# A change to a kernel

A Trainium2 kernel in raw Bass. Each change is traced through the code before it is run; then its result is given, and at the end why.

## The inputs

The reference program's inputs, by name, type and shape:

~~~text
r_dense: float32 [2048, 13]
r_sparse_idx: int32 [2048, 26]
L0_rec_emb_tables: float32 [26, 12500, 64]
L0_rec_dw1: float32 [13, 64]
L0_rec_db1: float32 [64]
L0_rec_dw2: float32 [64, 64]
L0_rec_db2: float32 [64]
L0_rec_ow1: float32 [2079, 512]
L0_rec_ob1: float32 [512]
L0_rec_ow2: float32 [512, 256]
L0_rec_ob2: float32 [256]
L0_rec_ow3: float32 [256, 128]
L0_rec_ob3: float32 [128]
L0_rec_ow4: float32 [128, 1]
L0_rec_ob4: float32 [1]
~~~

## The kernel

This version passes the check below. Parts that the changes do not touch are left out, as marked.

~~~python
from contextlib import ExitStack
import numpy as np
import concourse.bass as bass
from concourse import mybir
F32 = mybir.dt.float32
I32 = mybir.dt.int32
U8 = mybir.dt.uint8
U32 = mybir.dt.uint32
ALU = mybir.AluOpType
ACT = mybir.ActivationFunctionType
P = 128
GROUPS = [(0, 4), (4, 8), (8, 12), (12, 13)]
BATCHES = [(0, 4), (4, 8), (8, 12), (12, 14), (14, 15), (15, 16)]
LAST = BATCHES[-1][0]
# ... lines 15 to 38 left out
):
    ND, B = dense_t.shape
    D = dw1.shape[1]
    H1, H2, H3 = ow1.shape[1], ow2.shape[1], ow3.shape[1]
    TILES = B // P
    NF = idx.shape[2]
    NP = NF // 2
    SLOTS = NF + 1
    NDELTA = (SLOTS - 1) // 2
    NPAIR = SLOTS * NDELTA
    QUAD = 32
    PC = 3
    PR = ow1_pairs.shape[0] // PC
    M1, M2 = H1 // P, H2 // P
    CHUNK = 512
    RING = 4
    NG = len(GROUPS)
# ... lines 56 to 62 stand in the diff
        def sb(name, shape, dt=F32):
            return ctx.enter_context(nc.sbuf_tensor(name, shape, dt))
        def psum(name, shape):
# ... lines 66 to 73 stand in the diff
        wrap = sb("wrap", [P, TILES, NF])
        idx_f = sb("idx_f", [P, TILES, NF])
        rows = sb("rows", [P, TILES, NF], U32)
        emb = sb("emb", [P, RING, NP, 2 * D])
        own = sb("own", [P, len(OWN), 2 * D])
        own_raw = sb("own_raw", [1, len(OWN) * P], I32)
        own_f = sb("own_f", [1, len(OWN) * P])
# ... lines 81 to 87 stand in the diff
        dense_sb = sb("dense_sb", [ND, B])
        dense_h = sb("dense_h", [D, B])
        dense_e = sb("dense_e", [D, B])
        dw1_sb = sb("dw1_sb", [ND, D])
        dw2_sb = sb("dw2_sb", [D, D])
        w1_sb = sb("w1_sb", [P, NP, H1])
        w1d_sb = sb("w1d_sb", [D, H1])
        w1p_sb = sb("w1p_sb", [PR, PC, H1])
        w2_sb = sb("w2_sb", [P, M1, H2])
        w3_sb = sb("w3_sb", [P, M2, H3])
        w4_sb = sb("w4_sb", [P, 1])
        bias_sb = sb("bias_sb", [P, 6])
        ident_sb = sb("ident_sb", [P, P])
        h1 = [sb(f"h1_{i}", [P, H1]) for i in range(2)]
        h1t = [sb(f"h1t{i}", [P, M1, N]) for i in range(2)]
        h2 = sb("h2", [P, M2, N])
        h3 = sb("h3", [P, N])
        y = sb("y", [1, B])
# ... lines 106 to 110 left out
        w1_in = [sem(f"w1_in{n}") for n in range(NG)]
        w1d_in = sem("w1d_in")
        w1p_in = sem("w1p_in")
        w234_in = sem("w234_in")
        gathered = [[sem(f"gathered{r}_{n}") for n in range(NG)] for r in range(RING)]
        last_gathered = [sem(f"last_gathered{i}") for i in range(2)]
        out_stored = sem("out_stored")
        idx_step = sem("idx_step")
        rows_in = sem("rows_in")
        consts_in = sem("consts_in")
        dense1_done = sem("dense1_done")
        dense2_done = sem("dense2_done")
        dense_h_ready = sem("dense_h_ready")
        dense_e_ready = sem("dense_e_ready")
        transposed = sem("transposed")
        feat_act = sem("feat_act")
        feat_dve = sem("feat_dve")
        dense_slot = sem("dense_slot")
# ... lines 129 to 135 stand in the diff
        pairs_turned = sem("pairs_turned")
        pairs_in = sem("pairs_in")
        l1_done = sem("l1_done")
        h1_ready = sem("h1_ready")
        h1_turned = sem("h1_turned")
        h1t_ready = sem("h1t_ready")
        l2_done = sem("l2_done")
# ... lines 143 to 150 stand in the diff
        last_ext = sem("last_ext")
        last_l1 = sem("last_l1")
        last_h1 = sem("last_h1")
        last_l2 = sem("last_l2")
        last_h2 = [sem(f"last_h2_{k}") for k in range(M2)]
        last_l3 = sem("last_l3")
        last_h3 = sem("last_h3")
        last_l4 = sem("last_l4")
        last_y = sem("last_y")
        own_in = sem("own_in")
        own_step = sem("own_step")
        own_rows = sem("own_rows")
        fetched = [sem(f"fetched{i}") for i in range(len(OWN))]
        w1_dram = ow1[D:D + NP * P, :].rearrange("(k p) n -> p k n", p=P)
        block = ctx.enter_context(nc.Block())
        def end_stage(t):
            if 4 <= t < 12:
                return divmod(t - 4, 4)
            return {12: (2, 0), 13: (2, 2), 14: (3, 2)}.get(t)
        def mid_stages(t):
            return {13: [(2, 1)], 14: [(2, 3), (3, 0), (3, 1)]}.get(t, [])
        def groups(t):
# ... lines 173 to 195 stand in the diff
            return own[:, OWN.index(t), :] if t in OWN and k == NP - 1 else emb[:, t % RING, k, :]
        def landed(t, n):
            a, b = GROUPS[n]
            return 16 * sum(2 * (b - a) - (n == NG - 1 and s in OWN) for s in range(t % RING, t + 1, RING))
        table_bytes = table.rearrange("r d -> (r d)").bitcast(U8)
        def fetch(eng, engine_type, a, b):
            _, at = nc.values_load_multi_w_load_instructions(
                own_at[0:1, a:b], engines=(engine_type,), min_val=0, max_val=(table.shape[0] - 1) * 4 * D,
                skip_runtime_bounds_check_because="DVE has clamped the rows")
            for r in range(a, b):
                eng.dma_start(own[r % P:r % P + 1, r // P, D:2 * D].bitcast(U8),
                              table_bytes[bass.ds(at[r - a], 4 * D)].rearrange("(o d) -> o d", o=1)
                              ).then_inc(fetched[r // P], 16)
        def upper_cols(b):
            return (BATCHES[b][1] - BATCHES[b][0]) * P
        @block.sync
        def _(sp):
            sp.dma_start(first_sb[:], first).then_inc(first_in, 16)
            sp.dma_start(ident_sb[:], ident).then_inc(ident_in, 16)
# ... lines 215 to 218 left out
            sp.dma_start(w1p_sb[:], ow1_pairs.rearrange("(c r) n -> r c n", r=PR)).then_inc(w1p_in, 16)
# ... lines 220 to 223 left out
            sp.dma_start(w3_sb[:], ow3.rearrange("(k p) n -> p k n", p=P)).then_inc(w234_in, 16)
            sp.dma_start(w4_sb[:], ow4).then_inc(w234_in, 16)
            for first_row in range(P, len(SP_OWN) * P, HELD):
                fetch(sp, mybir.EngineType.SP, first_row, first_row + HELD)
            for b, (a, e) in enumerate(BATCHES):
                if a == LAST:
                    sp.wait_ge(last_y, 1)
                else:
                    sp.wait_ge(upper_out, 4 * b + 4)
                sp.dma_start(out[a * P:e * P, :].rearrange("b o -> o b"), y[:, a * P:e * P]).then_inc(out_stored, 16)
            sp.wait_ge(out_stored, 16 * len(BATCHES))
        @block.gpsimd
        def _(pool):
            for t in range(TILES):
                pool.wait_ge(rows_in, min(t, 1) + 1)
                for n, (a, b) in enumerate(GROUPS):
# ... lines 240 to 246 stand in the diff
                        pool.indirect_dma_start(
                            out=pair_of(t, c // 2)[:, c % 2 * D:(c % 2 + 1) * D], out_offset=None, in_=table,
                            in_offset=bass.IndirectOffsetOnAxis(ap=rows[:, t, c:c + 1], axis=0),
                        ).then_inc(last_gathered[(c // 2 - a) // 2] if t == LAST and n == 2 else gathered[t % RING][n], 16)
        @block.vector
        def _(dve):
            step = 0
            last_row = first_sb[:, 2 * NF:2 * NF + 1].bitcast(F32)
            for a, b in ((0, 1), (1, TILES)):
                if a == 0:
                    dve.wait_ge(first_in, 16)
                    r = first_sb[:, NF:2 * NF].rearrange("p (o c) -> p o c", o=1)
                else:
                    dve.wait_ge(idx_in, 16)
                    r = idx_raw[:, a:b, :]
                w, f = wrap[:, a:b, :], idx_f[:, a:b, :]
# ... lines 263 to 269 left out
                                               op0=ALU.min, op1=ALU.add).then_inc(rows_in, 1)
                step += 2
            for i in range(2):
                nc.vector.memset(slots[i][:, :, :, SLOTS:QUAD], 0.0).then_inc(consts_in, 1)
                nc.vector.memset(pairs_b[i][:, NPAIR:NPAIR + 1], 1.0).then_inc(consts_in, 1)
                nc.vector.memset(pairs_b[i][:, NPAIR + 1:PC * PR], 0.0).then_inc(consts_in, 1)
            dve.wait_ge(own_in, 16)
            w, v_rows = own_f[:], table.shape[0] // NF
            nc.vector.tensor_scalar(w, own_raw[:], 0.0, float(V), ALU.is_lt, ALU.mult).then_inc(own_step, 1)
            dve.wait_ge(own_step, 1)
            nc.vector.scalar_tensor_tensor(out=w, in0=own_raw[:], scalar=float(-V), in1=w,
                                           op0=ALU.max, op1=ALU.add).then_inc(own_step, 1)
            dve.wait_ge(own_step, 2)
            nc.vector.tensor_scalar(w, w, float(V - 1), float((NF - 1) * v_rows), ALU.min, ALU.add).then_inc(own_step, 1)
            dve.wait_ge(own_step, 3)
            nc.vector.tensor_scalar(own_at[:], w, float(4 * D), None, ALU.mult).then_inc(own_rows, 1)
# ... lines 286 to 306 stand in the diff
                b = sum(t >= e for _, e in BATCHES)
# ... lines 308 to 330 stand in the diff
                nc.vector.tensor_scalar(h2[:, 1, 0:n], upper_ps(b, 1)[:, 0:n], bias_sb[:, OB2 + 1:OB2 + 2], 0.0,
                                        ALU.add, ALU.max).then_inc(upper_out, 1)
# ... lines 333 to 356 stand in the diff
                nc.vector.tensor_copy(g[:, SLOTS:SLOTS + NDELTA, SLOTS - NDELTA:SLOTS],
                                      g[:, 0:NDELTA, SLOTS - NDELTA:SLOTS]).then_inc(last_ext, 1)
                dve.wait_ge(last_ext, 1)
                flat = g[:].rearrange("p g f -> p (g f)")
                n = NDELTA + 1
                src = bass.AP(tensor=flat.tensor, offset=flat.offset + QUAD + n * (QUAD + 1),
                              ap=[flat.ap[0], [QUAD + 1, SLOTS - n], [QUAD, NDELTA]])
                nc.vector.tensor_copy(pairs_b[LAST % 2][:, n * NDELTA:NPAIR].rearrange("p (s d) -> p s d", d=NDELTA),
                                      src).then_inc(last_high, 1)
            def last_pairs_copy(c):
                dve.wait_ge(pairs_turned, LAST + 1 + c)
                nc.vector.tensor_copy(pairs[LAST % 2][:, c, :], last_turned(c)).then_inc(last_pairs_in[c], 1)
            def last_hidden2():
                dve.wait_ge(last_l2, 2)
                nc.vector.tensor_scalar(h2[:, 1, 0:P], last_ps(1)[:, 0:P], bias_sb[:, OB2 + 1:OB2 + 2], 0.0,
# ... lines 372 to 382 stand in the diff
                if t >= 1:
                    hidden1_turn(t - 1)
                for b, s in mid_stages(t):
                    if s == 1:
# ... lines 387 to 394 stand in the diff
            group_slots(15, 1)
            hidden1_turn(14)
            hidden2(4)
            last_group_slots(3)
            evac_half(3)
# ... lines 400 to 406 stand in the diff
            last_hidden2()
        @block.scalar
        def _(act):
            act.dma_start(bias_sb[:], biases).then_inc(dense_w_in, 16)
            act.dma_start(dense_sb[:], dense_t).then_inc(dense_w_in, 16)
            act.dma_start(dw1_sb[:], dw1).then_inc(dense_w_in, 16)
            act.dma_start(dw2_sb[:], dw2).then_inc(dense_w_in, 16)
            act.dma_start(idx_raw[:], idx).then_inc(idx_in, 16)
            act.wait_ge(dense_w_in, 4 * 16)
# ... lines 416 to 453 stand in the diff
                nc.scalar.copy(g[:, SLOTS:SLOTS + NDELTA, SLOTS - NDELTA:SLOTS],
                               g[:, 0:NDELTA, SLOTS - NDELTA:SLOTS]).then_inc(gram_ext, 1)
                act.wait_ge(gram_ext, t + 1)
                flat = g[:].rearrange("p g f -> p (g f)")
                src = bass.AP(tensor=flat.tensor, offset=flat.offset + QUAD,
                              ap=[flat.ap[0], [QUAD + 1, SLOTS], [QUAD, NDELTA]])
                nc.scalar.copy(pairs_b[t % 2][:, 0:NPAIR].rearrange("p (s d) -> p s d", d=NDELTA), src).then_inc(
                    pairs_picked, 1)
            def hidden1(t):
                act.wait_ge(l1_done, t + 1)
                nc.scalar.activation(h1[t % 2][:], l1_ps[t % 2][:], ACT.Relu).then_inc(h1_ready, 1)
            def hidden2(b):
                n = upper_cols(b)
                act.wait_ge(l2_done, 2 * b + 1)
                nc.scalar.activation(h2[:, 0, 0:n], upper_ps(b, 0)[:, 0:n], ACT.Relu,
                                     bias=bias_sb[:, OB2:OB2 + 1]).then_inc(upper_out, 1)
            def hidden3(b):
                n = upper_cols(b)
                act.wait_ge(l3_done, b + 1)
                nc.scalar.activation(h3[:, 0:n], upper_ps(b, 2)[:, 0:n], ACT.Relu,
                                     bias=bias_sb[:, OB3:OB3 + 1]).then_inc(upper_out, 1)
            def result(b):
                n, c = upper_cols(b), BATCHES[b][0] * P
                act.wait_ge(l4_done, b + 1)
                nc.scalar.activation(y[0:1, c:c + n], upper_ps(b, 3)[0:1, 0:n], ACT.Identity,
                                     bias=bias_sb[0:1, OB4:OB4 + 1]).then_inc(upper_out, 1)
            def dense_slots(t):
                src = dense_e[:, t * P:(t + 1) * P].rearrange("p (c h j) -> p h j c", h=2, j=HALF)
                for h in range(2):
                    last = nc.scalar.copy(slots[t % 2][h * D:(h + 1) * D, :, :, NF], src[:, h])
                last.then_inc(dense_slot, 1)
            def upper_act(b, s):
                if s == 0:
                    hidden2(b)
                elif s == 2:
                    hidden3(b)
                elif s == 3:
                    result(b)
# ... lines 492 to 511 stand in the diff
                n = NDELTA + 1
                src = bass.AP(tensor=flat.tensor, offset=flat.offset + QUAD,
                              ap=[flat.ap[0], [QUAD + 1, n], [QUAD, NDELTA]])
                nc.scalar.copy(pairs_b[LAST % 2][:, 0:n * NDELTA].rearrange("p (s d) -> p s d", d=NDELTA),
                               src).then_inc(last_low, 1)
            def last_pairs_copy(c):
                act.wait_ge(pairs_turned, LAST + 1 + c)
                nc.scalar.copy(pairs[LAST % 2][:, c, :], last_turned(c)).then_inc(last_pairs_in[c], 1)
# ... lines 520 to 526 stand in the diff
                nc.scalar.activation(h2[:, 0, 0:P], last_ps(0)[:, 0:P], ACT.Relu,
                                     bias=bias_sb[:, OB2:OB2 + 1]).then_inc(last_h2[0], 1)
            def fetch_some(i):
                a, b = (min(x * ACT_ROWS, len(ACT_OWN) * P) for x in (i, i + 1))
                if i == 0:
                    act.wait_ge(own_rows, 1)
                if a < b:
                    fetch(act, mybir.EngineType.Activation, len(SP_OWN) * P + a, len(SP_OWN) * P + b)
            def last_hidden3():
                act.wait_ge(last_l3, 1)
                nc.scalar.activation(h3[:, 0:P], last_ps(2)[:, 0:P], ACT.Relu,
                                     bias=bias_sb[:, OB3:OB3 + 1]).then_inc(last_h3, 1)
            def last_result():
                act.wait_ge(last_l4, 1)
                nc.scalar.activation(y[0:1, LAST * P:B], last_ps(3)[0:1, 0:P], ACT.Identity,
# ... lines 542 to 555 stand in the diff
                    upper_act(*stage)
                fetch_some(2 * t)
# ... lines 558 to 570 stand in the diff
            evac_features(15, 2)
            group_slots(15, 2)
            hidden3(4)
            last_group_slots(3)
            evac_half(3)
            last_group_slots(4)
            result(4)
            pick_low_pairs()
            last_pairs_copy(1)
            last_hidden1(0)
            last_hidden1(1)
            last_hidden2()
            last_hidden3()
            last_result()
        @block.tensor
# ... lines 586 to 615 stand in the diff
                a, b = LAST_GROUPS[n]
                if n in (2, 3):
                    pe.wait_ge(last_gathered[n - 2], 32 * (b - a))
                else:
                    pe.wait_ge(gathered[LAST % RING][3], landed(LAST, NG - 1))
# ... lines 621 to 652 stand in the diff
                    if n == 0:
                        if t == 0:
                            pe.wait_ge(w1d_in, 16)
                        if t >= 2:
                            pe.wait_ge(h1t_ready, t - 1)
                        nc.tensor.matmul(l1_ps[t % 2][:], dense_e[:, t * P:(t + 1) * P], w1d_sb[:],
                                         start=True, stop=False)
                    else:
                        if n in (1, 9):
                            pe.wait_ge(feat_act, 2 * t + 1 + n // 9)
                        if n in (5, 13):
                            pe.wait_ge(feat_dve, 2 * t + 1 + n // 13)
                        if t == 0 and n % 4 == 1:
                            pe.wait_ge(w1_in[n // 4], 16)
                        nc.tensor.matmul(l1_ps[t % 2][:], feat[t % 2][:, n - 1, :], w1_sb[:, n - 1, :],
                                         start=False, stop=False)
            def pairs1(t):
                if t == 0:
                    pe.wait_ge(w1p_in, 16)
                pe.wait_ge(pairs_in, t + 1)
                for c in range(PC):
                    mm = nc.tensor.matmul(l1_ps[t % 2][:], pairs[t % 2][:, c, :], w1p_sb[:, c, :],
                                          start=False, stop=c == PC - 1)
                mm.then_inc(l1_done, 1)
            def turn_hidden1(t):
                pe.wait_ge(h1_ready, t + 1)
                for m in range(M1):
                    mm = nc.tensor.transpose(l1_ps[t % 2][:, m * P:(m + 1) * P], h1[t % 2][:, m * P:(m + 1) * P],
                                             ident_sb[:])
                mm.then_inc(h1_turned, 1)
            def upper(b, s, evacuated):
                n = upper_cols(b)
                pe.wait_ge(slots_dve, evacuated)
# ... lines 686 to 692 stand in the diff
                        pe.wait_ge(w234_in, 48)
                if s in (0, 1):
                    for k in range(M1):
                        mm = nc.tensor.matmul(upper_ps(b, s)[:, 0:n], w2_sb[:, k, s * P:(s + 1) * P], h1t[b % 2][:, k, 0:n],
                                              start=(k == 0), stop=(k == M1 - 1))
                    mm.then_inc(l2_done, 1)
                elif s == 2:
                    for k in range(M2):
                        mm = nc.tensor.matmul(upper_ps(b, s)[:, 0:n], w3_sb[:, k, :], h2[:, k, 0:n],
                                              start=(k == 0), stop=(k == M2 - 1))
# ... lines 703 to 721 stand in the diff
                for c in range(PC):
                    if c == 1:
                        pe.wait_ge(last_high, 1)
# ... lines 725 to 736 stand in the diff
                            pe.wait_ge(feat_act, 2 * LAST + 1 + n // 9 + n // 11)
                        if n in (5, 11, 13):
                            pe.wait_ge(feat_dve, 2 * LAST + 1 + n // 11 + n // 13)
                        w, x = w1_sb[:, n - 1, :], feat[LAST % 2][:, n - 1, :]
                    for m in parts:
                        nc.tensor.matmul(last_l1_ps(m), w[:, m * P:(m + 1) * P], x,
                                         start=(n == 0 and m % 2 == 0), stop=False)
            def last_pairs1():
                for c in range(PC):
                    pe.wait_ge(last_pairs_in[c], 1)
                    for m in range(M1):
                        mm = nc.tensor.matmul(last_l1_ps(m), w1p_sb[:, c, m * P:(m + 1) * P],
                                              pairs[LAST % 2][:, c, :], start=False, stop=c == PC - 1 and m % 2 == 1)
                        if c == PC - 1 and m % 2 == 1:
                            mm.then_inc(last_l1, 1)
            def last_layer2():
                for part in range(2):
                    pe.wait_ge(last_h1, part + 1)
                    for s in range(M2):
                        for k in (2 * part, 2 * part + 1):
                            mm = nc.tensor.matmul(last_ps(s)[:, 0:P], w2_sb[:, k, s * P:(s + 1) * P],
                                                  h1t[1][:, k, 0:P], start=(k == 0), stop=(k == M1 - 1))
                        if part == 1:
                            mm.then_inc(last_l2, 1)
            def last_layer3():
                for k in range(M2):
                    pe.wait_ge(last_h2[k], 1)
                    mm = nc.tensor.matmul(last_ps(2)[:, 0:P], w3_sb[:, k, :], h2[:, k, 0:P],
                                          start=(k == 0), stop=(k == M2 - 1))
                mm.then_inc(last_l3, 1)
            def last_layer4():
                pe.wait_ge(last_h3, 1)
                nc.tensor.matmul(last_ps(3)[0:1, 0:P], w4_sb[:], h3[:, 0:P], start=True, stop=True).then_inc(last_l4, 1)
# ... lines 770 to 779 stand in the diff
                    turn_hidden1(t - 1)
                features1(t, 5, 9)
                for stage in mid_stages(t):
                    upper(*stage, 2 * t + 1)
# ... lines 784 to 797 stand in the diff
            turn_hidden1(14)
# ... lines 799 to 816 stand in the diff
            last_pairs1()
            last_layer2()
            last_layer3()
            last_layer4()
def pair_rows(slots, deltas, emb_of_slot):
    n = len(emb_of_slot)
    number = {}
    for f in range(n):
        for g in range(f + 1, n):
            number[f, g] = len(number)
    order = []
    for s in range(slots):
        for d in range(1, deltas + 1):
            f, g = emb_of_slot[s], emb_of_slot[(s + d) % slots]
            order.append(number[min(f, g), max(f, g)])
    return order
def kernel(**inputs):
# ... lines 834 to 838 left out
    NF, V, D = x["emb_tables"].shape
    B = x["r_dense"].shape[0]
    NP, SLOTS = NF // 2, NF + 1
# ... lines 842 to 845 left out
    ow1_pairs[0:351] = x["ow1"][SLOTS * D:][_np.array(pair_rows(SLOTS, NF // 2, emb_of_slot))]
# ... lines 847 to 880 left out
~~~

## The check

Each version is built for the chip and then run in the instruction-level simulator with its race detector on. The run must end, and the outputs must be finite and agree with the reference within bounds. A version can fail by a data race, a semaphore race, a deadlock, NaN or inf, wrong values, a read of memory that it has not written, or a refusal by the build. The simulator fills memory that was never written with NaN and refuses most reads of bytes that still belong to an earlier tile.

## Change 1, to the kernel above

~~~diff
--- before.py
+++ after.py
@@ -56,7 +56,6 @@
     N = max(b - a for a, b in BATCHES) * P
     SETS = P // QUAD
     HALF = QUAD // 2
-    GCOLS = SETS * SLOTS
     assert PR * PC >= NPAIR + 1 and PR <= P and 2 * D == P and H3 == P and H1 == CHUNK and GROUPS[-1][1] == NP
     assert TILES == BATCHES[-1][1] == 16
     with ExitStack() as ctx:
@@ -66,8 +65,8 @@
             return ctx.enter_context(nc.psum_tensor(name, shape, F32))
         def sem(name):
             return ctx.enter_context(nc.semaphore(name))
-        tr_ps = psum("tr_ps", [P, 2, CHUNK])
-        gram_ps = psum("gram_ps", [P, SETS, CHUNK])
+        tr_ps = psum("tr_ps", [P, NG, CHUNK])
+        gram_ps = psum("gram_ps", [P, 2, CHUNK])
         l1_ps = [psum(f"l1_ps{i}", [P, CHUNK]) for i in range(2)]
         first_sb = sb("first_sb", [P, 2 * NF + 1], I32)
         idx_raw = sb("idx_raw", [P, TILES, NF], I32)
@@ -81,7 +80,6 @@
         own_at = sb("own_at", [1, len(OWN) * P], U32)
         feat = [sb(f"feat{i}", [P, NP, P]) for i in range(2)]
         slots = [sb(f"slots{i}", [P, HALF, SETS, QUAD]) for i in range(2)]
-        gram_c = sb("gram_c", [P, QUAD, SLOTS])
         gram_b = [sb(f"gram_b{i}", [P, SLOTS + NDELTA, QUAD]) for i in range(2)]
         pairs_b = [sb(f"pairs_b{i}", [P, PC * PR]) for i in range(2)]
         pairs = [sb(f"pairs{i}", [PR, PC, P]) for i in range(2)]
@@ -129,7 +127,6 @@
         slots_act = sem("slots_act")
         slots_dve = sem("slots_dve")
         gram_done = sem("gram_done")
-        gram_copied = sem("gram_copied")
         gram_turned = sem("gram_turned")
         gram_ext = sem("gram_ext")
         pairs_picked = sem("pairs_picked")
@@ -143,8 +140,6 @@
         l3_done = sem("l3_done")
         l4_done = sem("l4_done")
         upper_out = sem("upper_out")
-        last_two = sem("last_two")
-        last_moved = sem("last_moved")
         last_low = sem("last_low")
         last_high = sem("last_high")
         last_pairs_in = [sem(f"last_pairs_in{c}") for c in range(PC)]
@@ -173,23 +168,18 @@
             return LAST_GROUPS if t == LAST else GROUPS
         def out_count(stage):
             return 4 * stage[0] + stage[1] + 1
+        def bank(t, n):
+            return (0, 1, 0, 1, 3)[n] if t == LAST else n
         def upper_ps(b, s):
             if b == 3 and s < 2:
-                return gram_ps[:, 2 + s, :]
+                return tr_ps[:, 0, s * 2 * P:(s + 1) * 2 * P]
             if b == 4:
-                return l1_ps[0][:] if s == 1 else gram_ps[:, 3, :]
+                return l1_ps[0][:, s * P:(s + 1) * P]
             return tr_ps[:, 1, :]
         def last_ps(s):
             return l1_ps[0][:] if s == 1 else tr_ps[:, 0 if s == 2 else 1, :]
-        def two_ps(h, part):
-            return ((tr_ps[:, 1, :], gram_ps[:, 3, :]), (l1_ps[0][:], tr_ps[:, 0, :]))[h][part]
-        def two_move(h, part, q):
-            rows_q = slice(q * QUAD, (q + 1) * QUAD)
-            n = HALF // 2
-            src = two_ps(h, part)[rows_q, 0:n * 2 * SLOTS].rearrange("p (j c g) -> p j c g", c=2, g=SLOTS)[:, :, q - 2, :]
-            dst = gram_ps[rows_q, h, part * n * QUAD:(part + 1) * n * QUAD].rearrange(
-                "p (j g) -> p j g", g=QUAD)[:, :, 0:SLOTS]
-            return dst, src
+        def turned(c):
+            return tr_ps[0:PR, NG - 1, (c + 1) * P:(c + 2) * P]
         def last_turned(c):
             return (tr_ps[0:PR, 0, 0:P], tr_ps[0:PR, 1, 0:P], l1_ps[0][0:PR, 0:P])[c]
         def pair_of(t, k):
@@ -240,7 +230,7 @@
                     if n == 0 and t >= 2:
                         pool.wait_ge(transposed, t * NG - 4)
                         pool.wait_ge(h1_turned, t - 1)
-                        pool.wait_ge(gram_done, 2 * t - 2)
+                        pool.wait_ge(gram_done, t - 1)
                     for c in range(2 * a, 2 * b):
                         if t in OWN and c == NF - 1:
                             continue
@@ -286,21 +276,21 @@
             dve.wait_ge(dense_w_in, 4 * 16)
             def evac_features(t, n):
                 a, b = groups(t)[n]
-                src = tr_ps[:, n % 2, 0:(b - a) * P].rearrange("p (k c) -> p k c", c=P)
+                src = tr_ps[:, bank(t, n), 0:(b - a) * P].rearrange("p (k c) -> p k c", c=P)
                 dve.wait_ge(transposed, t * NG + n + 1)
                 nc.vector.tensor_copy(feat[t % 2][:, a:b, :], src).then_inc(feat_dve, 1)
             def group_slots(t, n):
                 a, b = groups(t)[n]
                 dve.wait_ge(transposed, t * NG + n + 1)
                 for half, base in ((0, a), (1, NP + a)):
-                    src = tr_ps[half * D:(half + 1) * D, n % 2, 0:(b - a) * P].rearrange(
+                    src = tr_ps[half * D:(half + 1) * D, bank(t, n), 0:(b - a) * P].rearrange(
                         "p (k c h j) -> p h j c k", k=b - a, h=2, j=HALF)
                     for h in range(2):
                         last = nc.vector.tensor_copy(slots[t % 2][h * D:(h + 1) * D, :, :, base:base + b - a], src[:, h])
                 last.then_inc(slots_dve, 1)
             def pairs_copy(t):
                 dve.wait_ge(pairs_turned, t + 1)
-                nc.vector.tensor_copy(pairs[t % 2][:], tr_ps[0:PR, 0, 0:PC * P].rearrange(
+                nc.vector.tensor_copy(pairs[t % 2][:], tr_ps[0:PR, NG - 1, P:(PC + 1) * P].rearrange(
                     "p (c b) -> p c b", b=P)).then_inc(pairs_in, 1)
             def hidden1_turn(t):
                 dve.wait_ge(h1_turned, t + 1)
@@ -308,23 +298,12 @@
                 c = (t - BATCHES[b][0]) * P
                 nc.vector.tensor_copy(h1t[b % 2][:, :, c:c + P],
                                       l1_ps[t % 2][:].rearrange("p (m b) -> p m b", b=P)).then_inc(h1t_ready, 1)
-            def gram_copies(t, half):
-                dve.wait_ge(gram_done, 2 * t + half + 1)
-                if half == 0 and t >= 1:
-                    dve.wait_ge(gram_turned, t)
-                for q in (2, 3):
-                    rows_q = slice(q * QUAD, (q + 1) * QUAD)
-                    src = gram_ps[rows_q, :, 0:SETS * GCOLS].rearrange(
-                        "p (h k) (r c g) -> p h k r c g", h=2, r=SETS, c=SETS)[:, :, :, :, q, :]
-                    dst = gram_c[rows_q].rearrange("p (h w k r) g -> p h w k r g", h=2, w=2, k=2)[:, :, half]
-                    last = nc.vector.tensor_copy(dst, src)
-                last.then_inc(gram_copied, 1)
             def turn_gram(t):
-                dve.wait_ge(gram_copied, 4 * t + 4)
+                dve.wait_ge(gram_done, t + 1)
                 if t >= 2:
                     dve.wait_ge(pairs_picked, t - 1)
-                nc.vector.transpose(gram_b[t % 2][:, 0:SLOTS, :],
-                                    gram_c[:].rearrange("p i g -> p g i")).then_inc(gram_turned, 1)
+                src = gram_ps[:].rearrange("p h (j g) -> p g (h j)", g=QUAD)[:, 0:SLOTS, :]
+                nc.vector.transpose(gram_b[t % 2][:, 0:SLOTS, :], src).then_inc(gram_turned, 1)
             def hidden2(b):
                 n = upper_cols(b)
                 dve.wait_ge(l2_done, 2 * b + 2)
@@ -333,24 +312,14 @@
             def last_group_slots(n):
                 a, b = groups(LAST)[n]
                 dve.wait_ge(transposed, LAST * NG + n + 1)
-                src = tr_ps[0:D, n % 2, 0:(b - a) * P].rearrange("p (k c h j) -> p h j c k", k=b - a, h=2, j=HALF)
+                src = tr_ps[0:D, bank(LAST, n), 0:(b - a) * P].rearrange("p (k c h j) -> p h j c k", k=b - a, h=2, j=HALF)
                 for h in range(2):
                     last = nc.vector.tensor_copy(slots[LAST % 2][h * D:(h + 1) * D, :, :, a:b], src[:, h])
                 last.then_inc(slots_dve, 1)
             def evac_half(n):
                 a, b = LAST_GROUPS[n]
-                src = tr_ps[0:D, n % 2, 0:(b - a) * P].rearrange("p (k c) -> p k c", c=P)
+                src = tr_ps[0:D, bank(LAST, n), 0:(b - a) * P].rearrange("p (k c) -> p k c", c=P)
                 nc.vector.tensor_copy(feat[LAST % 2][0:D, a:b, :], src).then_inc(feat_dve, 1)
-            def move_twos():
-                for part in range(2):
-                    dve.wait_ge(last_two, 2 * part + 2)
-                    for h in range(2):
-                        last = nc.vector.tensor_copy(*two_move(h, part, 3))
-                last.then_inc(last_moved, 1)
-            def turn_last_gram():
-                dve.wait_ge(gram_done, 2 * LAST + 1)
-                src = gram_ps[:, 0:2, :].rearrange("p k (j g) -> p g (k j)", g=QUAD)[:, 0:SLOTS, :]
-                nc.vector.transpose(gram_b[LAST % 2][:, 0:SLOTS, :], src).then_inc(gram_turned, 1)
             def pick_high_pairs():
                 g = gram_b[LAST % 2]
                 dve.wait_ge(gram_turned, LAST + 1)
@@ -372,11 +341,9 @@
                                         ALU.add, ALU.max).then_inc(last_h2[1], 1)
             for t in range(LAST):
                 if t >= 1:
-                    gram_copies(t - 1, 0)
+                    turn_gram(t - 1)
                     if end_stage(t - 1) and end_stage(t - 1)[1] == 1:
                         hidden2(end_stage(t - 1)[0])
-                    gram_copies(t - 1, 1)
-                    turn_gram(t - 1)
                     pairs_copy(t - 1)
                 evac_features(t, 1)
                 group_slots(t, 1)
@@ -387,8 +354,6 @@
                         hidden2(b)
                 evac_features(t, 3)
                 group_slots(t, 3)
-            gram_copies(14, 0)
-            gram_copies(14, 1)
             turn_gram(14)
             pairs_copy(14)
             evac_features(15, 1)
@@ -400,7 +365,7 @@
             last_group_slots(4)
             dve.wait_ge(slots_act, 2 * LAST + 4)
             evac_features(15, 4)
-            turn_last_gram()
+            turn_gram(LAST)
             pick_high_pairs()
             last_pairs_copy(0)
             last_pairs_copy(2)
@@ -416,38 +381,27 @@
             for c in range(B // CHUNK):
                 cols = slice(c * CHUNK, (c + 1) * CHUNK)
                 act.wait_ge(dense1_done, c + 1)
-                nc.scalar.activation(dense_h[:, cols], gram_ps[0:D, c, :], ACT.Relu,
+                nc.scalar.activation(dense_h[:, cols], tr_ps[0:D, c, :], ACT.Relu,
                                      bias=bias_sb[0:D, DB1:DB1 + 1]).then_inc(dense_h_ready, 1)
             for c in range(B // CHUNK):
                 cols = slice(c * CHUNK, (c + 1) * CHUNK)
                 act.wait_ge(dense2_done, c + 1)
-                nc.scalar.activation(dense_e[:, cols], gram_ps[0:D, c, :], ACT.Relu,
+                nc.scalar.activation(dense_e[:, cols], tr_ps[0:D, c, :], ACT.Relu,
                                      bias=bias_sb[0:D, DB2:DB2 + 1]).then_inc(dense_e_ready, 1)
             act.wait_ge(dense_e_ready, B // CHUNK)
             def evac_features(t, n):
                 a, b = groups(t)[n]
-                src = tr_ps[:, n % 2, 0:(b - a) * P].rearrange("p (k c) -> p k c", c=P)
+                src = tr_ps[:, bank(t, n), 0:(b - a) * P].rearrange("p (k c) -> p k c", c=P)
                 act.wait_ge(transposed, t * NG + n + 1)
                 nc.scalar.copy(feat[t % 2][:, a:b, :], src).then_inc(feat_act, 1)
             def group_slots(t, n):
                 a, b = groups(t)[n]
                 for half, base in ((0, a), (1, NP + a)):
-                    src = tr_ps[half * D:(half + 1) * D, n % 2, 0:(b - a) * P].rearrange(
+                    src = tr_ps[half * D:(half + 1) * D, bank(t, n), 0:(b - a) * P].rearrange(
                         "p (k c h j) -> p h j c k", k=b - a, h=2, j=HALF)
                     for h in range(2):
                         last = nc.scalar.copy(slots[t % 2][h * D:(h + 1) * D, :, :, base:base + b - a], src[:, h])
                 last.then_inc(slots_act, 1)
-            def gram_copies(t, half):
-                act.wait_ge(gram_done, 2 * t + half + 1)
-                if half == 0 and t >= 1:
-                    act.wait_ge(gram_turned, t)
-                for q in (0, 1):
-                    rows_q = slice(q * QUAD, (q + 1) * QUAD)
-                    src = gram_ps[rows_q, :, 0:SETS * GCOLS].rearrange(
-                        "p (h k) (r c g) -> p h k r c g", h=2, r=SETS, c=SETS)[:, :, :, :, q, :]
-                    dst = gram_c[rows_q].rearrange("p (h w k r) g -> p h w k r g", h=2, w=2, k=2)[:, :, half]
-                    last = nc.scalar.copy(dst, src)
-                last.then_inc(gram_copied, 1)
             def pick_pairs(t):
                 act.wait_ge(gram_turned, t + 1)
                 g = gram_b[t % 2]
@@ -492,20 +446,14 @@
             def last_group_slots(n):
                 a, b = groups(LAST)[n]
                 act.wait_ge(transposed, LAST * NG + n + 1)
-                src = tr_ps[D:2 * D, n % 2, 0:(b - a) * P].rearrange("p (k c h j) -> p h j c k", k=b - a, h=2, j=HALF)
+                src = tr_ps[D:2 * D, bank(LAST, n), 0:(b - a) * P].rearrange("p (k c h j) -> p h j c k", k=b - a, h=2, j=HALF)
                 for h in range(2):
                     last = nc.scalar.copy(slots[LAST % 2][h * D:(h + 1) * D, :, :, NP + a:NP + b], src[:, h])
                 last.then_inc(slots_act, 1)
             def evac_half(n):
                 a, b = LAST_GROUPS[n]
-                src = tr_ps[D:P, n % 2, 0:(b - a) * P].rearrange("p (k c) -> p k c", c=P)
+                src = tr_ps[D:P, bank(LAST, n), 0:(b - a) * P].rearrange("p (k c) -> p k c", c=P)
                 nc.scalar.copy(feat[LAST % 2][D:P, a:b, :], src).then_inc(feat_act, 1)
-            def move_twos():
-                for part in range(2):
-                    act.wait_ge(last_two, 2 * part + 2)
-                    for h in range(2):
-                        last = nc.scalar.copy(*two_move(h, part, 2))
-                last.then_inc(last_moved, 1)
             def pick_low_pairs():
                 act.wait_ge(gram_turned, LAST + 1)
                 flat = gram_b[LAST % 2][:].rearrange("p g f -> p (g f)")
@@ -520,7 +468,7 @@
             def last_hidden1(part):
                 m = slice(2 * part, 2 * part + 2)
                 act.wait_ge(last_l1, part + 1)
-                src = (l1_ps[LAST % 2][:, 0:2 * P], gram_ps[:, 2, 0:2 * P])[part].rearrange("p (m b) -> p m b", b=P)
+                src = (l1_ps[LAST % 2][:, 0:2 * P], tr_ps[:, 2, 0:2 * P])[part].rearrange("p (m b) -> p m b", b=P)
                 nc.scalar.activation(h1t[1][:, m, 0:P], src, ACT.Relu).then_inc(last_h1, 1)
             def last_hidden2():
                 act.wait_ge(last_l2, 1)
@@ -542,14 +490,12 @@
                                      bias=bias_sb[0:1, OB4:OB4 + 1]).then_inc(last_y, 1)
             for t in range(LAST):
                 if t >= 1:
-                    gram_copies(t - 1, 0)
                     if end_stage(t - 1):
                         upper_act(*end_stage(t - 1))
+                    pick_pairs(t - 1)
                 evac_features(t, 0)
                 group_slots(t, 0)
                 if t >= 1:
-                    gram_copies(t - 1, 1)
-                    pick_pairs(t - 1)
                     hidden1(t - 1)
                 dense_slots(t)
                 for stage in mid_stages(t):
@@ -558,13 +504,11 @@
                 evac_features(t, 2)
                 group_slots(t, 2)
                 fetch_some(2 * t + 1)
-            gram_copies(14, 0)
             hidden3(3)
-            gram_copies(14, 1)
-            result(3)
+            pick_pairs(14)
             evac_features(15, 0)
             group_slots(15, 0)
-            pick_pairs(14)
+            result(3)
             hidden1(14)
             dense_slots(15)
             hidden2(4)
@@ -586,30 +530,28 @@
         def _(pe):
             pe.wait_ge(dense_w_in, 4 * 16)
             for c in range(B // CHUNK):
-                nc.tensor.matmul(gram_ps[0:D, c, :], dw1_sb[:], dense_sb[:, c * CHUNK:(c + 1) * CHUNK],
+                nc.tensor.matmul(tr_ps[0:D, c, :], dw1_sb[:], dense_sb[:, c * CHUNK:(c + 1) * CHUNK],
                                  start=True, stop=True).then_inc(dense1_done, 1)
             for c in range(B // CHUNK):
                 pe.wait_ge(dense_h_ready, c + 1)
-                nc.tensor.matmul(gram_ps[0:D, c, :], dw2_sb[:], dense_h[:, c * CHUNK:(c + 1) * CHUNK],
+                nc.tensor.matmul(tr_ps[0:D, c, :], dw2_sb[:], dense_h[:, c * CHUNK:(c + 1) * CHUNK],
                                  start=True, stop=True).then_inc(dense2_done, 1)
             pe.wait_ge(ident_in, 16)
             pe.wait_ge(consts_in, 6)
             pe.wait_ge(dense_e_ready, B // CHUNK)
             def transposes(t, n):
                 a, b = GROUPS[n]
-                if n >= 2:
-                    pe.wait_ge((slots_act, slots_dve)[n % 2], 2 * t + 1)
+                if n == 0 and t == LAST:
+                    pe.wait_ge(upper_out, out_count((3, 1)))
                 if n == 1 and t >= 1 and end_stage(t - 1):
                     pe.wait_ge(upper_out, out_count(end_stage(t - 1)))
-                if n == 2 and t >= 1:
+                if n == 3 and t >= 1:
                     pe.wait_ge(pairs_in, t)
-                if n == 3 and mid_stages(t):
-                    pe.wait_ge(upper_out, out_count(mid_stages(t)[0]))
                 pe.wait_ge(gathered[t % RING][n], landed(t, n))
                 if t in OWN and n == NG - 1:
                     pe.wait_ge(fetched[OWN.index(t)], 16 * P)
                 for k in range(a, b):
-                    last = nc.tensor.transpose(tr_ps[:, n % 2, (k - a) * P:(k - a + 1) * P], pair_of(t, k),
+                    last = nc.tensor.transpose(tr_ps[:, bank(t, n), (k - a) * P:(k - a + 1) * P], pair_of(t, k),
                                                ident_sb[:])
                 last.then_inc(transposed, 1)
             def last_transposes(n):
@@ -621,32 +563,30 @@
                     if LAST in OWN:
                         pe.wait_ge(fetched[OWN.index(LAST)], 16 * P)
                 for k in range(a, b):
-                    last = nc.tensor.transpose(tr_ps[:, n % 2, (k - a) * P:(k - a + 1) * P], pair_of(LAST, k),
+                    last = nc.tensor.transpose(tr_ps[:, bank(LAST, n), (k - a) * P:(k - a + 1) * P], pair_of(LAST, k),
                                                ident_sb[:])
                 last.then_inc(transposed, 1)
-            def turn_pairs(t, evacuated):
-                pe.wait_ge(slots_act, evacuated)
+            def turn_pairs(t):
                 pe.wait_ge(pairs_picked, t + 1)
                 for c in range(PC):
-                    mm = nc.tensor.transpose(tr_ps[0:PR, 0, c * P:(c + 1) * P],
-                                             pairs_b[t % 2][:, c * PR:(c + 1) * PR], ident_sb[:])
+                    mm = nc.tensor.transpose(turned(c), pairs_b[t % 2][:, c * PR:(c + 1) * PR], ident_sb[:])
                 mm.then_inc(pairs_turned, 1)
-            def gram(t, half):
-                if half == 0:
+            def gram(t):
+                if t == LAST:
+                    pe.wait_ge(slots_act, 2 * LAST + 4)
+                    pe.wait_ge(slots_dve, 2 * LAST + 3)
+                else:
                     pe.wait_ge(dense_slot, t + 1)
                     pe.wait_ge(slots_act, 2 * t + 2)
                     pe.wait_ge(slots_dve, 2 * t + 2)
-                    if t == 14:
-                        pe.wait_ge(upper_out, out_count((3, 1)))
-                if 2 * t + half > 0:
-                    pe.wait_ge(gram_copied, 4 * t + 2 * half)
-                for j in range(half * HALF // 2, (half + 1) * HALF // 2):
-                    for h in range(2):
-                        x = slots[t % 2][h * D:(h + 1) * D, j]
-                        bank, r = 2 * h + j // SETS % 2, j % SETS
-                        mm = nc.tensor.matmul(gram_ps[:, bank, r * GCOLS:(r + 1) * GCOLS],
-                                              x.rearrange("p c f -> p (c f)"), x[:, :, 0:SLOTS],
-                                              start=True, stop=True)
+                if t >= 1:
+                    pe.wait_ge(gram_turned, t)
+                for j in range(HALF):
+                    for c in range(SETS):
+                        for h in range(2):
+                            x = slots[t % 2][h * D:(h + 1) * D, j, c]
+                            mm = nc.tensor.matmul(gram_ps[c * QUAD:(c + 1) * QUAD, h, j * QUAD:j * QUAD + SLOTS],
+                                                  x, x[:, 0:SLOTS], start=True, stop=True)
                 mm.then_inc(gram_done, 1)
             def features1(t, a, b):
                 for n in range(a, b):
@@ -686,7 +626,7 @@
                 if b + s > 0 and (b, s) not in ((3, 1), (4, 1)):
                     pe.wait_ge(upper_out, 4 * b + s)
                 if (b, s) == (3, 0):
-                    pe.wait_ge(gram_copied, 4 * 13 + 4)
+                    pe.wait_ge(slots_act, 2 * 14 + 1)
                 if s == 0:
                     pe.wait_ge(h1t_ready, BATCHES[b][1])
                     if b == 0:
@@ -703,19 +643,6 @@
                     mm.then_inc(l3_done, 1)
                 else:
                     nc.tensor.matmul(upper_ps(b, s)[0:1, 0:n], w4_sb[:], h3[:, 0:n], start=True, stop=True).then_inc(l4_done, 1)
-            def last_gram():
-                pe.wait_ge(slots_act, 2 * LAST + 4)
-                pe.wait_ge(slots_dve, 2 * LAST + 3)
-                pe.wait_ge(feat_act, 2 * LAST + 3)
-                pe.wait_ge(feat_dve, 2 * LAST + 3)
-                pe.wait_ge(upper_out, out_count((4, 3)))
-                for j in range(HALF):
-                    for c in range(SETS):
-                        for h in range(2):
-                            x = slots[LAST % 2][h * D:(h + 1) * D, j, c]
-                            mm = nc.tensor.matmul(gram_ps[c * QUAD:(c + 1) * QUAD, h, j * QUAD:j * QUAD + SLOTS],
-                                                  x, x[:, 0:SLOTS], start=True, stop=True)
-                mm.then_inc(gram_done, 1)
             def turn_last_pairs():
                 pe.wait_ge(feat_dve, 2 * LAST + 3)
                 pe.wait_ge(last_low, 1)
@@ -725,12 +652,11 @@
                     nc.tensor.transpose(last_turned(c), pairs_b[LAST % 2][:, c * PR:(c + 1) * PR],
                                         ident_sb[:]).then_inc(pairs_turned, 1)
             def last_l1_ps(m):
-                return (l1_ps[LAST % 2][:], gram_ps[:, 2, :])[m // 2][:, m % 2 * P:(m % 2 + 1) * P]
+                return (l1_ps[LAST % 2][:], tr_ps[:, 2, :])[m // 2][:, m % 2 * P:(m % 2 + 1) * P]
             def last_features1(a, b, parts=range(M1)):
                 for n in range(a, b):
                     if n == 0:
                         pe.wait_ge(h1t_ready, LAST - 1)
-                        pe.wait_ge(gram_copied, 4 * LAST)
                         w, x = w1d_sb[:], dense_e[:, LAST * P:B]
                     else:
                         if n in (1, 9, 11):
@@ -770,10 +696,9 @@
             for t in range(LAST):
                 transposes(t, 0)
                 if t >= 1:
-                    gram(t - 1, 1)
+                    turn_pairs(t - 1)
                 features1(t, 0, 5)
                 if t >= 1:
-                    turn_pairs(t - 1, 2 * t + 1)
                     pairs1(t - 1)
                 transposes(t, 1)
                 if t >= 1:
@@ -784,14 +709,13 @@
                 transposes(t, 2)
                 transposes(t, 3)
                 features1(t, 9, 14)
-                gram(t, 0)
+                gram(t)
                 if end_stage(t):
                     upper(*end_stage(t), 2 * t + 2)
-            gram(14, 1)
+            transposes(15, 0)
+            turn_pairs(14)
             upper(3, 3, 30)
-            transposes(15, 0)
             last_features1(0, 5)
-            turn_pairs(14, 31)
             pairs1(14)
             pe.wait_ge(upper_out, 16)
             transposes(15, 1)
@@ -799,18 +723,19 @@
             last_features1(5, 9)
             upper(4, 0, 31)
             upper(4, 1, 31)
-            pe.wait_ge(pairs_in, 15)
+            pe.wait_ge(slots_act, 2 * LAST + 1)
             last_transposes(2)
             upper(4, 2, 31)
             last_features1(9, 10)
+            pe.wait_ge(slots_dve, 2 * LAST + 1)
             last_transposes(3)
             last_features1(10, 11)
-            pe.wait_ge(dense_slot, LAST + 1)
-            pe.wait_ge(slots_act, 2 * LAST + 2)
+            pe.wait_ge(pairs_in, LAST)
             last_transposes(4)
             upper(4, 3, 31)
             last_features1(11, 12, (0, 1))
-            last_gram()
+            pe.wait_ge(dense_slot, LAST + 1)
+            gram(LAST)
             last_features1(11, 12, (2, 3))
             last_features1(12, 14)
             turn_last_pairs()
~~~

### Trace

1. Hunks in order.
 - `GCOLS` goes. `tr_ps` becomes `[P, NG, CHUNK]` (4 banks), `gram_ps` 2 banks.
 - `gram_c`, `gram_copied`, `last_two`, `last_moved` go.
 - New `bank(t, n)`: n for t < 15, `(0,1,0,1,3)[n]` for tile 15. `upper_ps` moves batch 3 stages 0/1 into `tr_ps` bank 0 and all of batch 4 into quarters of `l1_ps[0]`. `two_*` go; `turned(c)` is bank 3, columns 128 to 511.
 - Pool waits `gram_done >= t - 1`.
 - DVE and ACT: evacuations use `bank`; `pairs_copy` reads bank 3; `gram_copies` go; `turn_gram` transposes straight from `gram_ps`, also for tile 15.
 - ACT: dense layers read `tr_ps`; `last_hidden1` part 1 reads `tr_ps` bank 2; `pick_pairs` moves earlier, `result(3)` later.
 - PE: dense layers write `tr_ps`; waits of `transposes` change; `turn_pairs` loses its slots wait; `gram` is one block per tile; (3,0) waits `slots_act` 29; `last_gram` goes; `last_l1_ps` uses `tr_ps` bank 2; the main sequence is reordered.

2. PSUM space: 4 + 2 + 1 + 1 = 8 banks of 2 KiB, as before (2 + 4 + 2). SBUF shrinks. It fits.

3. Does the new gram have the right layout? For each j of 16, c of 4 and h of 2 the output is partitions 32c..32c+31, bank h, columns 32j..32j+26, with K = 64 rows starting at 0 or 64. The two row tiles h write different banks, so no two row tiles meet in one bank. `turn_gram` views `p h (j g) -> p g (h j)` and keeps g < 27, thus 32 columns per block, all written. A sample is 32c + 16h + j by the `(k c h j)` split, and the transposed partition is 32c + (16h + j). The order matches, and columns 27..31 of each slot group are not read.

4. Is `gram_ps` reused safely? `gram(t)` waits `gram_turned >= t`, which is `turn_gram(t-1)` done. `turn_gram(t)` waits `gram_done >= t + 1`. For t = 0 the bank is fresh, t = 7 waits 7, t = 15 waits 15. `gram_b[t % 2]` is protected by `pairs_picked >= t - 1`. Pool's `gram_done >= t - 1` covers tiles through t - 2, the same set that `2 * t - 2` covered. Counts agree.

5. Ordinary tiles, banks 0 to 3. `transposes(t, 0..3)` of tile t may start only after `gram(t-1)`, which waits `slots_act >= 2t` and `slots_dve >= 2t`, so all four banks of tile t-1 have been read. Bank 3 is also written by `turn_pairs(t-1)`, read by `pairs_copy(t-1)`, and `transposes(t,3)` waits `pairs_in >= t`. Bank 1 is shared with the upper stages: `upper(*end_stage(t), 2t+2)` comes after the evacuation, and `transposes(t+1,1)` waits `out_count(end_stage(t))`. At t = 13 the middle stage (2,1) gives count 10, and (2,2) waits 10. No conflict in these.

6. Could the reordering deadlock? PE in tile t: transposes 0, then `turn_pairs(t-1)` needing `pairs_picked >= t`. ACT gives it after `end_stage(t-1)`, whose PE part was issued already, and after DVE's `turn_gram(t-1)`, which needs only `gram_done >= t`. DVE's `pairs_copy(t-1)` follows from `pairs_turned`. At the tail ACT runs `hidden3(3)`, `pick_pairs(14)`, group 0, `result(3)`; PE runs (3,2), transposes(15,0), `turn_pairs(14)`, (3,3). Each needed step precedes its waiter. No cycle.

7. Batch 3 now puts stages 0 and 1 in one bank: `return tr_ps[:, 0, s * 2 * P:(s + 1) * 2 * P]`, columns 0..255 and 256..511 of bank 0. Is PE kept off that bank while stage 0 is read? At t = 14, `upper(3,0)` waits `upper_out >= 12`, `slots_act >= 29`, `h1t_ready >= 14`, runs four matmuls, and the last increments `l2_done` to 7. ACT's `hidden2(3)` waits `l2_done >= 2 * b + 1` = 7 and reads columns 0..255 on all 128 partitions. PE's next stage is `upper(3,1)`. Its waits are `slots_dve >= 29`, already met, and the `upper_out` wait is skipped by `(b, s) not in ((3, 1), (4, 1))`. So PE writes columns 256..511 of bank 0, on all quadrants, while ACT may read the same bank. No semaphore lies between the two.

8. Do disjoint columns excuse this? By the Trainium skill's page "PSUM — Partial Sum Buffer", a TensorE write and a ScalarE read in one bank × quadrant collide even at different columns; the hardware raises `PSUM_COLLISION` and readers may get wrong data. With `l2_done` at 7 raised by the last matmul of stage 0, the following stage 1 matmuls are ready at once, so overlap is expected. The same page lists two readers too: DVE's `hidden2(3)` waits only `l2_done >= 8` and can read bank 0 while ACT is still reading it. Formerly the two stages lay in `gram_ps` banks 2 and 3, which made the skipped wait harmless.

9. Batch 4 has the same form: `return l1_ps[0][:, s * P:(s + 1) * P]`. `upper(4,0)` raises `l2_done` to 9, ACT's `hidden2(4)` reads columns 0..127, and `upper(4,1)`, with its wait skipped, writes 128..255 of the same bank. Formerly stage 0 had `gram_ps` bank 3 to itself. Stages (4,2) and (4,3) wait `upper_out` 18 and 19, so they are ordered.

10. Tile 15's remainder. `transposes(15,0)` waits `upper_out >= 14`, so batch 3 has left bank 0. Group 2 returns to bank 0 after `slots_act >= 31`, group 3 to bank 1 after `slots_dve >= 31`, group 4 to bank 3 after `pairs_in >= 15`. `last_features1` writes bank 2 after `gram(14)` saw `slots_act >= 30`. The deleted `upper_out >= 20` of `last_gram` protected `l1_ps[0]` from `turn_last_pairs`; `last_low` follows `result(4)` on ACT's strict FIFO, and `feat_dve >= 33` covers bank 1. `gram(LAST)` waits 34 and 33, which are the last counts of the two slot semaphores. These hold.

11. Would values go wrong first in the simulator? Stage 1's `start=True` clears only written-bits after stage 0 is complete and leaves its data, so the arithmetic alone would be right. What remains is the unordered access of one bank by two engines, first at (3,1) against `hidden2(3)`, again at (4,1) against `hidden2(4)`. The remaining doubt is whether the detector judges by bank or by bytes; the check counts a bank conflict as a data race. The forecast is a data race at batch 3's second-layer stages.

Verdict before the run: it fails with a data race (chance of passing: 20 in 100).

### Result

The version failed with a data race.

~~~text
PsumBankConflict: PSUM bank conflict (core 0): Activation READ(tr_ps) and the earlier PE WRITE(tr_ps) both use PSUM bank 0, partitions 0-31, and nothing orders them: the earlier instruction is PE instruction #2376 and engine Activation is only synchronized with PE instructions through #2372.
Prior Instruction I-8701 :  PE Matmult out=[dt.float32@tr_ps_set+256:[[2048, 128], [1, 256]]] in=[dt.float32@h1t1_set+1536:[[2048, 128], [1, 256]], dt.float32@w2_sb_set+896:[[1024, 128], [1, 128]]] start_tensor_calc=False stop_tensor_calc=True tile_size=(128, 128) tile_position=(0, 0)  update:S[l2_done]++1
Current Instruction I-5963 : ACT Activation wait:S[l2_done]>=7 out=[dt.float32@h2_set:[[1024, 128], [1, 256]]] in=[dt.float32@tr_ps_set:[[2048, 128], [1, 256]], dt.float32@bias_sb_set:[[6, 128], [1, 1]], 1, 0] func=ActivationFunctionType.Relu  update:S[upper_out]++1
~~~

## Trying a fix

Step 7 found it (step 9 its batch 4 twin): PE #2376, stage (3,1)'s last matmul, has offset 256 in `tr_ps` bank 0, while ACT's `l2_done` >= 7 covers only #2372. Separate free banks, 1 and 3, cure both, including the paired reads, without serialising the stages.

~~~diff
--- before.py
+++ after.py
@@ -173,7 +173,7 @@
         def upper_ps(b, s):
             if b == 3 and s < 2:
-                return tr_ps[:, 0, s * 2 * P:(s + 1) * 2 * P]
+                return tr_ps[:, s, :]
             if b == 4:
-                return l1_ps[0][:, s * P:(s + 1) * P]
+                return tr_ps[:, NG - 1, :] if s == 1 else l1_ps[0][:, s * P:(s + 1) * P]
             return tr_ps[:, 1, :]
         def last_ps(s):
~~~

Stage (3,1) takes bank 1, free at `upper_out` 12 and `slots_dve` 29; (3,2) waits for 14. Stage (4,1) takes bank 3, free since `pairs1(14)` waited for `pairs_in` 15; (4,2) waits for 18 before `last_transposes(4)` writes there. PSUM size and counts stay the same. The remaining risk is a second conflict in the reordered tail that the first fault hid, though its printed waits recount correctly. Chance of passing: 86 in 100.

The patched version passed the check.

The run confirms that the reported conflict on bank 0 is gone and that no other fault showed in the reordered tail. Both edits passed together, so the batch 4 edit is not proven alone, and the patched version was not run on a chip. The patch cures the fault. It gives up only the packing of stages 0 and 1 into one bank. Dropping the exception for (3, 1) and (4, 1) in `upper` would also order them, at the cost of the stages' overlap.

## Why change 1 failed

The deciding rule is in the message and on the Trainium skill's PSUM page: two engines must be ordered per bank and quadrant even when the columns differ. Before the change separate banks made the skipped wait harmless; for batch 4 they were `gram_ps` bank 3 for stage 0 and `l1_ps[0]` for stage 1.

A run on a chip could go wrong: that page measured `PSUM_COLLISION` and wrong reads for a TensorE write against a ScalarE read, at disjoint columns too.

The trace in hindsight. The forecast was right, and by the real cause. Steps 7 and 8 decided it.

Step 9 is false in "stage 0 had `gram_ps` bank 3 to itself": stages 0, 2 and 3 of batch 4 used it, and only stage 1 lay in `l1_ps[0]`. Its second fault, (4,1) against `hidden2(4)`, was not run alone. The patched version lacks it, with stage 0 in `l1_ps[0]` and stage 1 in `tr_ps` bank 3.

Step 6 is false in "needs only `gram_done >= t`": from tile 2 on `turn_gram` also waits for `pairs_picked`, as step 4 says. That wait is for picks of an earlier tile, so no cycle follows.

Step 10 is false about the deleted `upper_out >= 20`: in the kernel before the change stage 1 was the only stage of batch 4 in `l1_ps[0]`, and the wait of (4,2) for 18 already ordered its reads. The step's conclusion about the changed kernel stands, by `last_low` after `result(4)`.

Step 8's overlap of the DVE and ACT reads was not reported either; the patched version puts the two reads in different banks. The first result settles step 11's doubt: the detector judges by bank, since columns 0..255 and 256..511 were reported.

To carry over. When PSUM outputs that had separate banks are packed into one, look for every wait that was skipped because the banks differed: accesses by any two of TensorE, ScalarE and VectorE, two reads included, need an order per bank and quadrant, even at disjoint columns.
